# A change to a kernel

A Trainium2 kernel in raw Bass. Each change is traced through the code before it is run; then its result is given, and at the end why.

## The inputs

From the reference program:

~~~python
kernel_name = 'mk_adaln_d1_jaxref_r8_e8f9ed'
~~~

The reference program's inputs, by name, type and shape:

~~~text
L0_attn_x: float32 [8, 256, 128]
L0_attn_W_qkv: float32 [384, 128]
L0_attn_W_o: float32 [128, 128]
L0_ffn_W1: float32 [128, 512]
L0_ffn_b1: float32 [512]
L0_ffn_W2: float32 [512, 128]
L0_ffn_b2: float32 [128]
L0_ffn_ln_gamma: float32 [128]
L0_ffn_ln_beta: float32 [128]
L0_ffn_Wr: float32 [128, 8]
L0_ffn_br: float32 [8]
L0_c: float32 [8, 128]
L0_wmod: float32 [128, 768]
~~~

## The kernel

This version passes the check below. Parts that the changes do not touch are left out, as marked.

~~~python
from contextlib import ExitStack
import math
import numpy as np
import concourse.bass as bass
from concourse import mybir
F32 = mybir.dt.float32
BF16 = mybir.dt.bfloat16
U32 = mybir.dt.uint32
ALU = mybir.AluOpType
ACT = mybir.ActivationFunctionType
AX = mybir.AxisListType
P = 128
B, S, D = 8, 256, 128
NH, HD = 16, 8
NBLK = S // P
FF = 512
NC = FF // P
NE = 8
G = 4
HG = NH // G
NPART = 3
R_PROD = NPART * NPART * HD
R_BIAS = 6
R_MAX = 2
R_S = R_PROD + R_BIAS
R_E = R_S + R_MAX
M_LAG, E_LAG = 7, 12
SEL0 = 4
AT_N1, AT_T, AT_QK, AT_SPLIT, AT_LO, AT_V = 0, 1, 2, 3, 4, 4
AT_NMT = M_LAG + G
AT_OT, AT_Y = E_LAG + G + 1, E_LAG + G + 2
NBITS = 31
NEG = -1.0e30
EPS = 1e-5
ROTS = 3
K_STAT = int(P * FF * 0.1 / 2)
K_B1 = int(FF * 0.1 / 2)
K_B2 = int(D * 0.1 / 2)
ROWS_STEP, VEC_STEP, WO_STEP = 2, 3, 8
ROW_DMAS = 4
T_END = AT_Y + G * (B - 1) + 1
LN_STAT_AT = {37: 0, 41: 1, 43: 2}
LN_USE_AT = {38: 0, 42: 1, 44: 2}
LN_NEXT_AT = {39: 0, 43: 1, 45: 2}
W1_STEP, W2_STEP = 36, 40
B1_STEP, B2_STEP = 3, 7
FFN_STEP = E_LAG + B * G
assert SEL0 + NBITS < W1_STEP and AT_Y + G * 5 < 43
NPAIR = B // 2
POOL_SETS = 12
def adaln_block(nc, x, w_qkv, w_o, w1, b1, w2, b2, gamma, beta, wr, br, c, wmod,
                k_const, q_const, ident_c, mask_c, parts_dram, rows_dram, out):
    with ExitStack() as ctx:
        def sb(name, shape, dt=F32):
            return ctx.enter_context(nc.sbuf_tensor(name, shape, dt))
        def sem(name):
            return ctx.enter_context(nc.semaphore(name))
        x_all = sb("x_all", [P, B, NBLK, D])
        ident = sb("ident", [P, P])
        mask5 = sb("mask5", [P, HG + 1, P], BF16)
        ones_b = sb("ones_b", [P, P], BF16)
        wqkv_in = sb("wqkv_in", [P, 3, D])
        wo_in = sb("wo_in", [P, D])
# ... lines 64 to 92 left out
        rowt = sb("rowt", [B, 2, D])
        rows_bc = sb("rows_bc", [P, B, 4, D])
        st1 = sb("st1", [P, B * NBLK, 6])
        mv1 = sb("mv1", [P, B * NBLK, 2])
# ... lines 97 to 108 left out
        PT = sb("PT", [P, 2, 3, HG * P])
        U = sb("U", [P, 2, S])
        rden = sb("rden", [P, NBLK, HG])
        A = sb("A", [P, 2, NBLK, D])
        AT = sb("AT", [P, S])
# ... lines 114 to 134 left out
        pr = sb("pr", [P, 2, 2, 4])
        hid = sb("hid", [P, 2, NC, 4 * P])
        yt = sb("yt", [P, 2, 4, D])
        ob = sb("ob", [P, 2, 4, D])
# ... lines 139 to 144 left out
        banks = [ctx.enter_context(nc.psum_tensor(f"bank{i}", [P, 512], F32)) for i in range(8)]
        psS, psE, psO, psU, psQ, psX = banks[0:2], banks[2:4], banks[4], banks[5], banks[6], banks[7]
# ... lines 147 to 162 left out
        stored = [sem(f"stored{i}") for i in range(2)]
# ... lines 164 to 166 left out
        ROT = lambda b: b % ROTS
        def batch_at(t, offset):
            k = t - offset
            return k // G if k >= 0 and k % G == 0 and k // G < B else None
        def lo_at(t):
            return 0 if t == AT_SPLIT else batch_at(t, AT_LO) or None
        def lagged(t, lag):
            k = t - lag
            return (k // G, k % G, k) if 0 <= k < B * G else (None, None, None)
        def sel_bit(t):
            n = t - SEL0
            return n if 0 <= n < NBITS else None
        SETS = {}
        count = 0
# ... lines 181 to 186 left out
        def _(sp):
            sp.dma_start(c_in[:, :], c).then_inc(q["c_in"], 16)
            sp.dma_start(x_all[:, 0], x[0].rearrange("(i p) d -> p i d", p=P)).then_inc(x_in[0], 16)
            sp.dma_start(wmod_sb[:, :], wmod).then_inc(q["wmod_in"], 16)
            for b in range(1, 3):
                sp.dma_start(x_all[:, b], x[b].rearrange("(i p) d -> p i d", p=P)).then_inc(x_in[b], 16)
            sp.dma_start(w1_sb[:, :], w1).then_inc(q["w1_in"], 16)
            sp.dma_start(w2_sb[:, :, :], w2.rearrange("(c p) d -> p c d", p=P)).then_inc(q["w2_in"], 16)
            sp.dma_start(b1_bc[:, :], b1.partition_broadcast(P)).then_inc(q["bc_in"], 16)
            sp.dma_start(b2_bc[:, :], b2.partition_broadcast(P)).then_inc(q["bc_in"], 16)
            sp.dma_start(vecs[0:NC, :], b1.rearrange("(c p) -> c p", p=P)).then_inc(q["vec_in"], 16)
            for r, vec in enumerate((b2, gamma, beta)):
                sp.dma_start(vecs[NC + r:NC + r + 1, :], vec.rearrange("(a n) -> a n", a=1)).then_inc(q["vec_in"], 16)
            sp.dma_start(wr_sb[:, :], wr).then_inc(q["vec_in"], 16)
            sp.dma_start(br_bc[:, :], br.partition_broadcast(P)).then_inc(q["vec_in"], 16)
            def load_rest():
                for b in range(3, B):
                    sp.dma_start(x_all[:, b], x[b].rearrange("(i p) d -> p i d", p=P)).then_inc(x_in[b], 16)
                sp.wait_ge(q["dve_set"], SETS["rows"])
                sp.dma_start(rows_dram, rows[:, :, :]).then_inc(q["rows_out"], 16)
                sp.wait_ge(q["rows_out"], 16)
                for i in range(ROW_DMAS):
                    bs = slice(i * B // ROW_DMAS, (i + 1) * B // ROW_DMAS)
                    sp.dma_start(rows_bc[:, bs].rearrange("p b r d -> p (b r d)"),
                                 rows_dram[bs].rearrange("b r d -> (b r d)").partition_broadcast(P)).then_inc(rows_in[i], 16)
            def stack(b):
                i = b % 2
                sp.wait_ge(q["split_done"], b + 1)
                sp.dma_start(parts_dram[b, 0:6].rearrange("s p t -> p s t"), part8[:, i]).then_inc(part_w[i], 16)
                sp.dma_start(parts_dram[b, 6:8].rearrange("s p t -> p s t"), part8[:, i, 3:5]).then_inc(part_w[i], 16)
                if b >= ROTS:
                    sp.wait_ge(q["e_done"], 3 * G * (b - ROTS + 1))
                sp.wait_ge(part_w[i], 32 * (b // 2 + 1))
                rowsz = NPART * HD
                for r in range(3):
                    sp.dma_start(Qs[rowsz * r:rowsz * (r + 1), ROT(b)],
                                 parts_dram[b, 0:3].rearrange("s (d h) t -> (s d) h t", d=HD)).then_inc(stack_in[ROT(b)], 16)
                    sp.dma_start(Ks[rowsz * r:rowsz * (r + 1), ROT(b)],
                                 parts_dram[b, 3 + r:6 + r].rearrange("s (d h) t -> (s d) h t", d=HD)).then_inc(stack_in[ROT(b)], 16)
            def mrows(b):
                sp.wait_ge(q["nmlo_done"], b + 1)
                sp.dma_start(Qs[R_S:R_S + 1, ROT(b)], nmT[:, b % 2, 0, :]).then_inc(mrow_in[b % 2], 16)
                sp.dma_start(Qs[R_S + 1:R_E, ROT(b)], nmT[:, b % 2, 1, :]).then_inc(mrow_in[b % 2], 16)
            for t in range(T_END):
                b = batch_at(t, AT_NMT)
                if b is not None:
                    mrows(b)
                b = lo_at(t)
                if b is not None:
                    stack(b)
                    if b == 0:
                        load_rest()
            for p in range(NPAIR):
                sp.wait_ge(q["ob_done"], p + 1)
                sp.dma_start(out[2 * p:2 * p + 2].rearrange("b (i t) d -> t (b i) d", t=P), ob[:, p % 2]).then_inc(stored[p % 2], 16)
            for s in stored:
                sp.wait_ge(s, 16 * NPAIR // 2)
        @block.gpsimd
        def _(gp):
            gp.memset(ones_b[:, :], 1.0).then_inc(q["pool_set"], 1)
            gp.memset(mhalf[:, :], -0.5).then_inc(q["pool_set"], 1)
            for i in range(4):
                gp.memset(Vx[:, i], 1.0).then_inc(q["pool_set"], 1)
            gp.memset(beta_w[:, :], 1.0).then_inc(q["pool_set"], 1)
            for col, k in enumerate((K_STAT - 1, P * FF - K_STAT,
                                     2 * (P * FF - K_STAT) - P * FF, 2 * (K_STAT - 1) - P * FF)):
                gp.memset(ktab[:, col:col + 1], float(k)).then_inc(q["pool_set"], 1)
            def rstd(n0, n1_, k):
                gp.wait_ge(q["ln_stat"], k)
                gp.tensor_scalar(ve1[:, n0:n1_], mv1[:, n0:n1_, 1], EPS, None, op0=ALU.add).then_inc(q["pool_self"], 1)
                gp.wait_ge(q["pool_self"], k)
                gp.tensor_tensor(rs1[:, n0:n1_], ve1[:, n0:n1_], mhalf[:, n0:n1_], op=ALU.pow).then_inc(q["ln_rstd"], 1)
            own = [B]
            def deviation(ready, p, ve, mv, rs, done):
                ks = slice(4 * p, 4 * p + 4)
                own[0] += 1
                gp.wait_ge(q[ready], p + 1)
                gp.tensor_scalar(ve[:, ks], mv[:, ks, 1], EPS, None, op0=ALU.add).then_inc(q["pool_self"], 1)
                gp.wait_ge(q["pool_self"], own[0])
                gp.tensor_tensor(rs[:, ks], ve[:, ks], mhalf[:, ks], op=ALU.pow).then_inc(q[done], 1)
            def second_ln(p):
                deviation("ln2_stat", p, ve1, mv1, rs1, "ln2_rstd")
            def router_ln(p):
                deviation("ln3_stat", p, ve3, mv3, rs3, "ln3_rstd")
            def c_exp(p):
                gp.wait_ge(q["logit_done"], p + 1)
                gp.tensor_tensor(ex[:, :, :], eul[:, :, :], lg[:, :, :], op=ALU.pow).then_inc(q["ex_done"], 1)
# ... lines 274 to 276 left out
            def rot(a):
                return a.rearrange("r (h t) -> r h t", h=NH).unsqueeze(1).broadcast_to([a.shape[0], ROTS, NH, S])
            gp.dma_start(Qs[R_PROD:R_S], rot(q_const)).then_inc(q["const_in"], 16)
            gp.dma_start(Ks[R_PROD:R_E], rot(k_const)).then_inc(q["const_in"], 16)
            gp.dma_start(mask5[:, :, :], mask_c.rearrange("p (h k) -> p h k", h=HG + 1)).then_inc(q["const_in"], 16)
            for t in range(T_END):
                if sel_bit(t) is not None:
# ... lines 284 to 288 left out
                b = batch_at(t, AT_QK)
                if b is not None and b + 1 < B:
                    rstd(NBLK * (b + 1), NBLK * (b + 2), b + 2)
                b, g, e = lagged(t, E_LAG)
                if b is not None:
                    for j in range(3):
                        gp.wait_ge(q["exp_done"], 3 * e + j + 1)
                        if j == 0:
                            v = PT[:, e % 2, 0].rearrange("p (h q) -> p h q", h=HG)
                        else:
                            v = PT[:, e % 2, j].rearrange("p (h q) -> p h q", h=2)[:, :, 0:P]
                        gp.affine_select(out=v, in_=v, compare_op=ALU.is_ge, fill=0.0, base=0,
# ... lines 301 to 303 left out
                if t - 1 in LN_NEXT_AT:
                    router_ln(LN_NEXT_AT[t - 1])
            for p in range(NPAIR):
                c_exp(p)
                if p == 0:
# ... lines 309 to 311 left out
        def _(act):
# ... lines 313 to 317 left out
            def exp_unit(t, j):
                b, g, e = lagged(t, E_LAG)
                if b is None:
                    return
                u = 3 * e + j
                act.wait_ge(q["e_done"], u + 1)
                if e >= 2 and j == 0:
                    act.wait_ge(q["pv_done"], e - 1)
                act.activation(PT[:, e % 2, j], psE[u % 2][:, :], ACT.Exp).then_inc(q["exp_done"], 1)
            def sign_mask(n, col, w):
                if n is None:
                    return
                act.wait_ge(q["cand_done"], n + 1)
                if n:
                    act.wait_ge(q["cnt_done"], n)
                act.activation(msk[:, col], w[:, :], ACT.Sign, bias=cand[:, col:col + 1].bitcast(F32),
                               scale=-(1.0 - 2.0 ** -24)).then_inc(q["m_act"], 1)
            def c_act_h(p):
                act.wait_ge(q["h2T_psum"], p + 1)
                if p >= 2:
                    act.wait_ge(q["f1_done"], 4 * 2 * (p - 1))
                    act.wait_ge(q["lgT_done"], p - 1)
                act.activation(h2T[:, p % 2], (psE[1] if p else psX)[:, :], ACT.Copy).then_inc(q["h2T_done"], 1)
            def c_act_l(p):
                act.wait_ge(q["lgT_done"], p + 1)
                if p:
                    act.wait_ge(q["lg_psum"], p)
                act.activation(lgT[:, :], psQ[0:NE, :], ACT.Copy).then_inc(q["lgT_out"], 1)
            def gelus(n):
                p, w = n // 2, n % 2
                for ch in range(NC):
                    act.wait_ge(q["f1_done"], 4 * n + ch + 1)
                    if n >= 2 and ch == 0:
                        act.wait_ge(q["f2_done"], n - 1)
                    if n == 1 and ch == 0:
                        act.wait_ge(q["b1p_done"], 1)
                    bias = b1p[:, ch:ch + 1] if w else cols[:, ch:ch + 1]
                    act.activation(hid[:, n % 2, ch, :], psF[(4 * n + ch) % 3][:, :], ACT.Gelu_apprx_tanh,
                                   bias=bias).then_inc(q["gelu_done"], 1)
            for t in range(T_END):
# ... lines 358 to 365 left out
                if b is not None:
                    act.wait_ge(q["nmT_done"], b + 1)
                    if b >= 2:
                        act.wait_ge(mrow_in[b % 2], 32 * (b // 2))
                    act.activation(nmT[:, b % 2, 0, :], psX[0:NH, 0:S], ACT.Copy).then_inc(q["nmhi_done"], 1)
                b = batch_at(t, AT_OT)
                if b is not None:
                    act.wait_ge(q["at_done"], b + 1)
                    if b:
                        act.wait_ge(q["y_done"], b)
                    act.activation(AT[:, :], psX[:, 0:S], ACT.Copy).then_inc(q["at_out"], 1)
                b = batch_at(t, AT_V)
                if b is not None:
# ... lines 379 to 390 left out
                if b is not None:
                    act.wait_ge(q["pv_done"], e + 1)
                    if e >= 2:
                        act.wait_ge(q["ut_done"], e - 1)
                    act.activation(U[:, e % 2], psO[:, 0:S], ACT.Copy).then_inc(q["u_done"], 1)
                exp_unit(t, 2)
                b = batch_at(t, AT_T)
# ... lines 398 to 423 left out
        def _(pe):
# ... lines 425 to 437 left out
            last.then_inc(q["pe_set"], 1)
            mm(psE[1][0:B, 0:512], c_s[:, :], wmod_sb[:, 2 * D:6 * D], start=True, stop=True).then_inc(q["pe_set"], 1)
            def vectors():
                pe.wait_ge(q["vec_in"], 16 * 6)
                tr(psS[1][:, 0:NC + 3], vecs[:, :], ident[0:NC + 3, 0:NC + 3]).then_inc(q["pe_set"], 1)
            def router_sums():
                pe.wait_ge(q["pool_set"], POOL_SETS)
                pe.wait_ge(q["dve_set"], SETS["beta"])
                mm(psO[:, 0:NE], beta_w[:, :], wrg[:, :], start=True, stop=True)
                mm(psO[:, NE:2 * NE], woTg[:, 0, :], wr_sb[:, :], start=True, stop=True).then_inc(q["pe_set"], 1)
            def s_unit(t, j):
                b, g, m = lagged(t, M_LAG)
                if b is None:
                    return
                u, r, bank = 3 * m + j, ROT(b), psS[(3 * m + j) % 2]
                if m == 0 and j == 0:
                    pe.wait_ge(q["const_in"], 16 * 3)
                    pe.wait_ge(q["dve_set"], SETS["all"])
                if g == 0 and j == 0:
                    pe.wait_ge(stack_in[r], 96 * (b // ROTS + 1))
                if u >= 2:
                    pe.wait_ge(q["max_done"], u - 1)
                if j == 0:
                    mm(bank[:, :], mask5[:, HG, :], mask5[:, 0:HG, :].rearrange("p h k -> p (h k)"), start=True, stop=False, skip_group_check=True)
                    for i in range(HG):
                        h = HG * g + i
                        last = mm(bank[:, i * P:(i + 1) * P], Qs[0:R_S, r, h, 0:P], Ks[0:R_S, r, h, 0:P],
                                  start=False, stop=True, skip_group_check=True)
                else:
                    mm(bank.rearrange("p (h k) -> p h k", h=2)[:, :, P:S], mask5[:, HG, :], mask5[:, 0:2, :],
                       start=True, stop=False, skip_group_check=True)
                    for i in range(2):
                        h = HG * g + 2 * (j - 1) + i
                        last = mm(bank[:, i * S:(i + 1) * S], Qs[0:R_S, r, h, P:S], Ks[0:R_S, r, h, :],
                                  start=False, stop=True, skip_group_check=True)
                last.then_inc(q["s_done"], 1)
            def e_unit(t, j):
                b, g, e = lagged(t, E_LAG)
                if b is None:
                    return
                u, r, bank = 3 * e + j, ROT(b), psE[(3 * e + j) % 2]
                if g == 0 and j == 0:
                    pe.wait_ge(mrow_in[b % 2], 32 * (b // 2 + 1))
                if u >= 2:
                    pe.wait_ge(q["exp_done"], u - 1)
                if j == 0:
                    for i in range(HG):
                        h = HG * g + i
                        last = mm(bank[:, i * P:(i + 1) * P], Ks[0:R_E, r, h, P:S], Qs[0:R_E, r, h, P:S],
                                  start=True, stop=True, skip_group_check=True)
                else:
                    for i in range(2):
                        h = HG * g + 2 * (j - 1) + i
                        last = mm(bank[:, i * S:(i + 1) * S], Ks[0:R_E, r, h, 0:P], Qs[0:R_E, r, h, :],
                                  start=True, stop=True, skip_group_check=True)
                last.then_inc(q["e_done"], 1)
            def pv(t):
                b, g, e = lagged(t, E_LAG + 1)
                if b is None:
                    return
                pe.wait_ge(q["sel_done"], 3 * e + 3)
                if g == 0:
                    pe.wait_ge(q["v_out"], b + 1)
                if e:
                    pe.wait_ge(q["u_done"], e)
                pt0 = PT[:, e % 2, 0].rearrange("p (h q) -> p h q", h=HG)
                for i in range(HG):
                    h = HG * g + i
                    mm(psO[32 * i:32 * i + 32, 0:S], Vx[:, b % 4, 0, h, :],
                       PT[:, e % 2, 1 + i // 2, (i % 2) * S:(i % 2 + 1) * S], start=True, stop=False,
                       skip_group_check=True)
                for i in range(HG):
                    h = HG * g + i
                    last = mm(psO[32 * i:32 * i + 32, P:S], Vx[:, b % 4, 1, h, :], pt0[:, i, :],
                              start=False, stop=True, skip_group_check=True)
                last.then_inc(q["pv_done"], 1)
            def ut(t):
                b, g, e = lagged(t, E_LAG + 1)
                if b is None:
                    return
                pe.wait_ge(q["u_done"], e + 1)
                if e:
                    pe.wait_ge(q["a_done"], e)
                for i in range(NBLK):
                    last = tr(psU[:, i * P:(i + 1) * P], U[:, e % 2, i * P:(i + 1) * P], ident[:, :])
                last.then_inc(q["ut_done"], 1)
            free_x = [None]
            def claim_x(reader):
                if free_x[0]:
                    pe.wait_ge(*free_x[0])
                free_x[0] = reader
            def c_pe_h(p):
                pe.wait_ge(q["h2_done"], p + 1)
                if p:
                    pe.wait_ge(q["h2T_done"], p)
                else:
                    claim_x((q["h2T_done"], 1))
                for i in range(4):
                    last = tr((psE[1] if p else psX)[:, i * P:(i + 1) * P], h2[:, p, i, :], ident[:, :])
                last.then_inc(q["h2T_psum"], 1)
            def c_pe_l(p):
                pe.wait_ge(q["h2T_done"], p + 1)
                if p:
                    pe.wait_ge(q["lgT_out"], p)
                mm(psQ[0:NE, :], wrg[:, :], h2T[:, p % 2], start=True, stop=True).then_inc(q["lgT_done"], 1)
            def c_pe_t(p):
                pe.wait_ge(q["lgT_out"], p + 1)
                claim_x((q["lg_read"], p + 1))
                for i in range(4):
                    last = tr(psX[:, i * NE:(i + 1) * NE], lgT[:, i * P:(i + 1) * P], ident[0:NE, 0:NE])
                last.then_inc(q["lg_psum"], 1)
            def f1(n):
                p, w = n // 2, n % 2
                wt = w1p if w else w1_sb
                if w == 0:
                    pe.wait_ge(q["h2T_done"], p + 1)
                if n == 1:
                    pe.wait_ge(q["pert_done"], 1)
                for ch in range(NC):
                    k = 4 * n + ch
                    if k == 0:
                        pe.wait_ge(q["max_done"], 3 * G * B)
                        pe.wait_ge(q["exp_done"], 3 * G * B)
                    if k >= 3:
                        pe.wait_ge(q["gelu_done"], k - 2)
                    mm(psF[k % 3][:, :], wt[:, ch * P:(ch + 1) * P], h2T[:, p % 2], start=True, stop=True).then_inc(q["f1_done"], 1)
            def f2(n):
                p, w = n // 2, n % 2
                wt, bank = (w2p, psU) if w else (w2_sb, psO)
                if p:
                    pe.wait_ge(q["y_read"], n - 1)
                if n == 1:
                    pe.wait_ge(q["pert_done"], 2)
                pe.wait_ge(q["gelu_done"], 4 * (n + 1))
                for i in range(4):
                    for ch in range(NC):
                        last = mm(bank[:, i * P:(i + 1) * P], hid[:, n % 2, ch, i * P:(i + 1) * P], wt[:, ch, :],
                                  start=(ch == 0), stop=(ch == NC - 1), skip_group_check=True)
                last.then_inc(q["f2_done"], 1)
            def count(n):
                if n is None:
                    return
                pe.wait_ge(q["m_dve"], n + 1)
                pe.wait_ge(q["m_act"], 2 * n + 2)
                pe.wait_ge(q["m_pool"], n + 1)
                claim_x((q["cnt_out"], n + 1))
                for col in range(4):
                    for ch in range(NC):
                        last = mm(psX[:, col * NC + ch:col * NC + ch + 1], msk[:, col, ch * P:(ch + 1) * P],
                                  ones_b[:, 0:1], start=True, stop=True, skip_group_check=True)
                last.then_inc(q["cnt_done"], 1)
            def total(n):
                if n is None:
                    return
                claim_x((q["cond_done"], n + 1))
                for ch in range(NC):
                    last = mm(psX[:, 0:4], ones_b[:, :], cnt[:, :, ch], start=(ch == 0), stop=(ch == NC - 1))
                last.then_inc(q["tot_done"], 1)
            for t in range(T_END):
                n = sel_bit(t)
                if t == B2_STEP + 3:
                    pe.wait_ge(q["b2m_done"], 1)
                    claim_x((q["b2p_done"], 1))
                    mm(psX[:, 0:2 * P], ones_b[:, :], b2m.rearrange("p a d -> p (a d)"), start=True, stop=True).then_inc(q["b2rank"], 1)
                b = batch_at(t, AT_NMT)
                if b is not None:
                    pe.wait_ge(q["max_done"], 3 * G * (b + 1))
                    claim_x((q["nmlo_done"], b + 1))
                    for i in range(NBLK):
                        last = tr(psX[0:NH, i * P:(i + 1) * P], nmax[:, b % 2, i, :], ident[:, :])
                    last.then_inc(q["nmT_done"], 1)
                b = batch_at(t, AT_V)
                if b is not None:
                    claim_x((q["v_out"], b + 1))
                    for i in range(NBLK):
                        last = mm(psX[:, i * P:(i + 1) * P], h1T[:, b % 2, i * P:(i + 1) * P], wvT[:, :], start=True, stop=True)
                    last.then_inc(q["v_done"], 1)
                b = batch_at(t, AT_OT)
                if b is not None:
                    pe.wait_ge(q["a_done"], G * (b + 1))
                    claim_x((q["at_out"], b + 1))
                    for i in range(NBLK):
                        last = tr(psX[:, i * P:(i + 1) * P], A[:, b % 2, i, :], ident[:, :])
                    last.then_inc(q["at_done"], 1)
                b = batch_at(t, AT_Y)
                if b is not None:
                    pe.wait_ge(q["wog_done"], b + 1)
                    claim_x((q["x2_done"], b + 1))
                    for i in range(NBLK):
                        last = mm(psX[:, i * P:(i + 1) * P], AT[:, i * P:(i + 1) * P], woTg[:, b, :], start=True, stop=True)
                    last.then_inc(q["y_done"], 1)
                s_unit(t, 0)
                e_unit(t, 0)
                s_unit(t, 1)
                e_unit(t, 1)
                pv(t)
                count(n)
                s_unit(t, 2)
                total(n)
                e_unit(t, 2)
                ut(t)
                b = batch_at(t, AT_T)
                if b is not None:
                    pe.wait_ge(q["n1_done"], b + 1)
                    if b == 0:
                        pe.wait_ge(q["dve_set"], SETS["silu"])
                    else:
                        pe.wait_ge(q["res_done"], b)
                    for i in range(NBLK):
                        last = tr(psQ[:, i * P:(i + 1) * P], n1[:, b % 2, i, :], ident[:, :])
                    last.then_inc(q["t_done"], 1)
                b = batch_at(t, AT_QK)
                if b is not None:
                    pe.wait_ge(q["h1_done"], b + 1)
                    for a in range(2):
                        last = mm(psQ[:, a * S:(a + 1) * S], wqkT[:, a, :], h1T[:, b % 2], start=True, stop=True)
                    last.then_inc(q["qk_done"], 1)
                if t == VEC_STEP - 1:
# ... lines 656 to 663 left out
            c_pe_t(0)
            for n in range(1, 2 * NPAIR + 1):
                if n < 2 * NPAIR:
                    f1(n)
                if n % 2 == 0 and n // 2 < NPAIR:
                    c_pe_t(n // 2)
                if n % 2 and (n + 1) // 2 < NPAIR:
                    c_pe_h((n + 1) // 2)
                f2(n - 1)
                if n % 2 and (n + 1) // 2 < NPAIR:
                    c_pe_l((n + 1) // 2)
        @block.vector
        def _(v):
            ve = nc.vector
            own = [0]
            def then_self(inst):
                own[0] += 1
                inst.then_inc(q["dve_self"], 1)
                v.wait_ge(q["dve_self"], own[0])
            def absolute(dst, src):
                return ve.tensor_scalar(dst.bitcast(U32), src.bitcast(U32), 0x7FFFFFFF, None, op0=ALU.bitwise_and)
            def ln1(b):
                v.wait_ge(x_in[b], 16)
                for i in range(NBLK):
                    last = ve.bn_stats(st1[:, 2 * b + i, :], x_all[:, b, i, :])
                then_self(last)
                for i in range(NBLK):
                    last = ve.bn_aggr(mv1[:, 2 * b + i, :], st1[:, 2 * b + i, :])
                last.then_inc(q["ln_stat"], 1)
            ln1(0)
            ds = lambda inst: inst.then_inc(q["dve_set"], 1)
            v.wait_ge(q["act_set"], 1)
            ds(ve.tensor_scalar(c_e[:, :], c_e[:, :], 1.0, None, op0=ALU.add))
            v.wait_ge(q["dve_set"], SETS["sil1"])
            ds(ve.reciprocal(c_e[:, :], c_e[:, :]))
# ... lines 699 to 723 left out
            def vector_columns():
                v.wait_ge(q["pe_set"], 5)
                ds(ve.tensor_copy(cols[:, :], psS[1][:, 0:NC + 3]))
                v.wait_ge(q["dve_set"], SETS["cols"])
                ds(ve.tensor_scalar(wrg[:, :], wr_sb[:, :], cols[:, NC + 1:NC + 2], None, op0=ALU.mult))
                ds(ve.tensor_copy(woTg[:, 0, :], cols[:, NC + 2:NC + 3].broadcast_to([P, P])))
            def router_constants():
                v.wait_ge(q["pe_set"], 6)
                ds(ve.tensor_copy(gsum[:, 0:NE], psO[:, 0:NE]))
                ds(ve.tensor_tensor(gsum[:, NE:2 * NE], psO[:, NE:2 * NE], br_bc[:, :], op=ALU.add))
                v.wait_ge(q["pool_set"], POOL_SETS)
            def or_next(dst, n):
                bit = 1 << (NBITS - 1 - n)
                ve.tensor_scalar(dst[:, 0:2], cur[:, 0:2], bit, None, op0=ALU.bitwise_or)
                return ve.tensor_scalar(dst[:, 2:4], cur[:, 2:4], bit - 1, None, op0=ALU.bitwise_or)
            def first_cand():
                then_self(ve.memset(cur[:, :], 0))
                v.wait_ge(q["act_set"], 3)
                then_self(or_next(cand, 0))
                or_next(nxt, 1).then_inc(q["cand_done"], 1)
            def dve_mask(n):
                v.wait_ge(q["cand_done"], n + 1)
                ve.tensor_scalar(msk[:, 0], w1a[:, :], cand[:, 0:1].bitcast(F32), None, op0=ALU.is_lt).then_inc(q["m_dve"], 1)
            def settle(n, between):
                bit = NBITS - 1 - n
                v.wait_ge(q["tot_done"], n + 1)
                ve.tensor_tensor(cond[:, :], psX[:, 0:4], ktab[:, :], op=ALU.is_le).then_inc(q["cond_done"], 1)
                between()
                v.wait_ge(q["cond_done"], n + 1)
# ... lines 753 to 764 left out
            def maxima(t, j):
                b, g, m = lagged(t, M_LAG)
                if b is None:
                    return
                if g == 0 and j == 0 and b >= 2:
                    v.wait_ge(q["nmT_done"], b - 1)
                v.wait_ge(q["s_done"], 3 * m + j + 1)
                bank = psS[(3 * m + j) % 2]
                if j == 0:
                    ve.tensor_reduce(nmax[:, b % 2, 0, HG * g:HG * (g + 1)], bank.rearrange("p (h k) -> p h k", h=HG),
                                     axis=AX.X, op=ALU.max, negate=True).then_inc(q["max_done"], 1)
                else:
                    h = HG * g + 2 * (j - 1)
                    ve.tensor_reduce(nmax[:, b % 2, 1, h:h + 2], bank.rearrange("p (h k) -> p h k", h=2),
                                     axis=AX.X, op=ALU.max, negate=True).then_inc(q["max_done"], 1)
            def second_stats(p):
                xp = x_all[:, 2 * p:2 * p + 2].rearrange("p b i d -> p (b i) d")
                v.wait_ge(q["x2_done"], 2 * p + 2)
                for i in range(4):
                    last = ve.bn_stats(st1[:, 4 * p + i, :], xp[:, i, :])
                then_self(last)
                for i in range(4):
                    last = ve.bn_aggr(mv1[:, 4 * p + i, :], st1[:, 4 * p + i, :])
                last.then_inc(q["ln2_stat"], 1)
            def second_use(p):
                xp = x_all[:, 2 * p:2 * p + 2].rearrange("p b i d -> p (b i) d")
                v.wait_ge(q["ln2_rstd"], p + 1)
                for i in range(4):
                    k = 4 * p + i
                    last = ve.tensor_scalar(n2[:, i, :], xp[:, i, :], mv1[:, k, 0:1], rs1[:, k:k + 1],
                                            op0=ALU.subtract, op1=ALU.mult)
                then_self(last)
                for i in range(ROW_DMAS):
                    v.wait_ge(rows_in[i], 16)
                for r, src in ((2, n2), (3, h2[:, p])):
                    for k in range(2):
                        ks = slice(2 * k, 2 * k + 2)
                        last = ve.tensor_tensor(h2[:, p, ks, :], src[:, ks, :],
                                                rows_bc[:, 2 * p + k, r, :].unsqueeze(1).broadcast_to([P, NBLK, D]),
                                                op=ALU.mult if r == 2 else ALU.add)
                    if r == 2:
                        then_self(last)
                last.then_inc(q["h2_done"], 1)
            def router_stats(p):
                v.wait_ge(q["h2_done"], p + 1)
                for i in range(4):
                    last = ve.bn_stats(st1[:, 4 * p + i, :], h2[:, p, i, :])
                then_self(last)
                for i in range(4):
                    last = ve.bn_aggr(mv3[:, 4 * p + i, :], st1[:, 4 * p + i, :])
                last.then_inc(q["ln3_stat"], 1)
            def router(p):
                ks = slice(4 * p, 4 * p + 4)
                e8 = lambda a: a.unsqueeze(2).broadcast_to([P, 4, NE])
                g8 = lambda a: a.unsqueeze(1).broadcast_to([P, 4, NE])
                v.wait_ge(q["ln3_stat"], p + 1)
                then_self(ve.tensor_tensor(lt[:, :, :], e8(mv3[:, ks, 0]), g8(gsum[:, 0:NE]), op=ALU.mult))
                v.wait_ge(q["lg_psum"], p + 1)
                ve.tensor_tensor(lg[:, :, :], psX[:, 0:4 * NE].rearrange("p (i e) -> p i e", i=4), lt[:, :, :],
                                 op=ALU.subtract).then_inc(q["lg_read"], 1)
                v.wait_ge(q["lg_read"], p + 1)
                v.wait_ge(q["ln3_rstd"], p + 1)
                then_self(ve.tensor_tensor(lg[:, :, :], lg[:, :, :], e8(rs3[:, ks]), op=ALU.mult))
                then_self(ve.tensor_tensor(lg[:, :, :], lg[:, :, :], g8(gsum[:, NE:2 * NE]), op=ALU.add))
                then_self(ve.tensor_reduce(lmax[:, :], lg[:, :, :], axis=AX.X, op=ALU.max))
                ve.tensor_tensor(lg[:, :, :], lg[:, :, :], e8(lmax[:, :]), op=ALU.subtract).then_inc(q["logit_done"], 1)
                v.wait_ge(q["ex_done"], p + 1)
                ve.tensor_reduce(esum[:, :], ex[:, :, :], axis=AX.X, op=ALU.add)
                then_self(ve.tensor_reduce(esum1[:, :], ex[:, :, 1:NE], axis=AX.X, op=ALU.add))
                then_self(ve.reciprocal(esum[:, :], esum[:, :]))
                ve.tensor_tensor(pr[:, p % 2, 0, :], ex[:, :, 0], esum[:, :], op=ALU.mult)
                then_self(ve.tensor_tensor(pr[:, p % 2, 1, :], esum1[:, :], esum[:, :], op=ALU.mult))
                if p:
                    v.wait_ge(q["ob_done"], p)
                for w in range(2):
                    last = ve.tensor_tensor(yt[:, w], (b2p_bc if w else b2_bc)[:, :].unsqueeze(1).broadcast_to([P, 4, D]),
                                            pr[:, p % 2, w, :].unsqueeze(2).broadcast_to([P, 4, D]), op=ALU.mult)
                then_self(last)
                then_self(ve.tensor_tensor(yt[:, 1], yt[:, 1], yt[:, 0], op=ALU.add))
            def combine(n):
                p, w = n // 2, n % 2
                bank = (psU if w else psO).rearrange("p (i d) -> p i d", i=4)
                v.wait_ge(q["f2_done"], n + 1)
                for i in range(4):
                    last = ve.scalar_tensor_tensor(yt[:, w, i], bank[:, i], pr[:, p % 2, w, i:i + 1], yt[:, 1 - w, i],
                                                   op0=ALU.mult, op1=ALU.add)
                last.then_inc(q["y_read"], 1)
                v.wait_ge(q["y_read"], n + 1)
                if w:
                    for k in range(2):
                        bs = slice(2 * k, 2 * k + 2)
                        last = ve.tensor_tensor(yt[:, 1, bs], yt[:, 1, bs],
                                                rows_bc[:, 2 * p + k, 1, :].unsqueeze(1).broadcast_to([P, NBLK, D]), op=ALU.mult)
                    if p >= 2:
                        v.wait_ge(stored[p % 2], 16 * (p // 2))
                    then_self(last)
                    ve.tensor_tensor(ob[:, p % 2], yt[:, 1], x_all[:, 2 * p:2 * p + 2].rearrange("p b i d -> p (b i) d"),
                                     op=ALU.add).then_inc(q["ob_done"], 1)
            def perturb(w, a, top, bot, dst):
                t0, t1 = msk[:, 0], msk[:, 1]
                then_self(ve.tensor_scalar(t0, a, top.bitcast(F32), None, op0=ALU.is_ge))
                then_self(ve.scalar_tensor_tensor(t1, a, bot.bitcast(F32), t0, op0=ALU.is_le, op1=ALU.is_gt))
                then_self(ve.tensor_tensor(t1, t1, t0, op=ALU.subtract))
                then_self(ve.scalar_tensor_tensor(dst, w, 0.8, t1, op0=ALU.mult, op1=ALU.mult))
                ve.tensor_tensor(dst, dst, w, op=ALU.add).then_inc(q["pert_done"], 1)
            def tiers(low, high, w, dst, tmp, k, done):
                then_self(ve.tensor_scalar(tmp, high, float(k - 1), None, op0=ALU.is_le))
                then_self(ve.scalar_tensor_tensor(dst, low, float(k - 1), tmp, op0=ALU.is_le, op1=ALU.is_gt))
                then_self(ve.tensor_tensor(dst, dst, tmp, op=ALU.subtract))
                then_self(ve.scalar_tensor_tensor(dst, w, 0.8, dst, op0=ALU.mult, op1=ALU.mult))
                ve.tensor_tensor(dst, dst, w, op=ALU.add).then_inc(q[done], 1)
            def b1_ranks(ch):
                if ch == 0:
                    v.wait_ge(q["bc_in"], 32)
                    absolute(colsa[:, :], cols[:, :])
                    then_self(absolute(b1a[:, :], b1_bc[:, :]))
                for k, op in enumerate((ALU.is_lt, ALU.is_gt)):
                    last = ve.tensor_scalar(yt[:, k].rearrange("p i d -> p (i d)"), b1a[:, :], colsa[:, ch:ch + 1], None,
                                            op0=op, op1=ALU.add, accum_out=rank[:, k, ch:ch + 1])
                then_self(last)
            def perturb_b1():
                tiers(rank[:, 0, :], rank[:, 1, :], cols[:, 0:NC], b1p[:, :], rtmp[:, :], K_B1, "b1p_done")
                then_self(absolute(b2a[:, :], b2_bc[:, :]))
                for k, op in enumerate((ALU.is_gt, ALU.is_lt)):
                    last = ve.tensor_scalar(b2m[:, k], b2a[:, :], colsa[:, NC:NC + 1], None, op0=op)
                last.then_inc(q["b2m_done"], 1)
            def perturb_b2():
                v.wait_ge(q["b2rank"], 1)
                tiers(psX[:, 0:P], psX[:, P:2 * P], b2_bc[:, :], b2p_bc[:, :], b2t[:, :], K_B2, "b2p_done")
            for t in range(T_END):
                n = sel_bit(t)
# ... lines 896 to 900 left out
                if b is not None:
                    v.wait_ge(q["nmhi_done"], b + 1)
                    ve.tensor_tensor(nmT[:, b % 2, 1, :], psX[0:NH, 0:S], nmT[:, b % 2, 0, :], op=ALU.subtract).then_inc(q["nmlo_done"], 1)
                b = batch_at(t, AT_Y)
                if b is not None:
                    v.wait_ge(q["y_done"], b + 1)
                    ve.tensor_tensor(x_all[:, b], x_all[:, b], psX[:, 0:S].rearrange("p (i d) -> p i d", i=NBLK),
                                     op=ALU.add).then_inc(q["x2_done"], 1)
                if t == B2_STEP + 3:
                    perturb_b2()
                maxima(t, 1)
                if n is not None:
                    v.wait_ge(q["cnt_done"], n + 1)
                    ve.tensor_copy(cnt.rearrange("p a c -> p (a c)"), psX[:, 0:4 * NC]).then_inc(q["cnt_out"], 1)
                maxima(t, 2)
                b, g, e = lagged(t, E_LAG + 1)
                def reciprocals():
                    if b is not None:
                        v.wait_ge(q["ut_done"], e + 1)
                        ve.reciprocal(rden[:, :, :], psU[:, 0:S].rearrange("p (i h r) -> p i h r", i=NBLK, h=HG)[:, :, :, HD]
                                      ).then_inc(q["rd_done"], 1)
                if n is not None:
                    settle(n, reciprocals)
                else:
                    reciprocals()
                if b is not None:
                    v.wait_ge(q["rd_done"], e + 1)
                    if g == 0 and b >= 2:
                        v.wait_ge(q["at_done"], b - 1)
                    pu = psU[:, 0:S].rearrange("p (i h r) -> p i h r", i=NBLK, h=HG)
                    ve.tensor_tensor(A[:, b % 2, :, HG * HD * g:HG * HD * (g + 1)].rearrange("p i (h d) -> p i h d", h=HG),
                                     pu[:, :, :, 0:HD], rden[:, :, :].unsqueeze(3).broadcast_to([P, NBLK, HG, HD]),
                                     op=ALU.mult).then_inc(q["a_done"], 1)
                b = batch_at(t, AT_SPLIT)
                if b is not None:
# ... lines 936 to 949 left out
                if b is not None:
# ... lines 951 to 953 left out
                    for i in range(NBLK):
                        k = 2 * b + i
                        last = ve.tensor_scalar(n1[:, b % 2, i, :], x_all[:, b, i, :], mv1[:, k, 0:1], rs1[:, k:k + 1],
                                                op0=ALU.subtract, op1=ALU.mult)
                    last.then_inc(q["n1_done"], 1)
                b = batch_at(t, AT_T)
                if b is not None and b + 1 < B:
                    ln1(b + 1)
                if t == ROWS_STEP:
                    make_rows()
                if t == VEC_STEP:
                    vector_columns()
                if t == VEC_STEP + 1:
                    router_constants()
                b = t - WO_STEP
                if 0 <= b < B:
                    v.wait_ge(rows_in[b * ROW_DMAS // B], 16)
                    ve.tensor_tensor(woTg[:, b, :], woT[:, :], rows_bc[:, b, 0, :], op=ALU.mult).then_inc(q["wog_done"], 1)
                if t == W1_STEP:
                    perturb(w1_sb[:, :], w1a[:, :], cur[:, 2:3], cur[:, 0:1], w1p[:, :])
                if t == W2_STEP:
                    flat = lambda a: a.rearrange("p c d -> p (c d)")
                    perturb(flat(w2_sb), w2a[:, :], cur[:, 1:2], cur[:, 3:4], flat(w2p))
                if 0 <= t - B1_STEP < NC:
                    b1_ranks(t - B1_STEP)
                if t == B2_STEP:
                    perturb_b1()
                for steps, work in ((LN_NEXT_AT, router_stats), (LN_STAT_AT, second_stats), (LN_USE_AT, second_use)):
                    if t in steps:
                        work(steps[t])
            router(0)
            second_stats(NPAIR - 1)
            second_use(NPAIR - 1)
            router_stats(NPAIR - 1)
            for n in range(2 * NPAIR):
                combine(n)
                if n % 2 and n // 2 + 1 < NPAIR:
                    router(n // 2 + 1)
def slopes():
    start = 2 ** (-2 ** (-(math.log2(NH) - 3)))
    return np.asarray([start * start ** i for i in range(NH)], np.float32)
def bf16_bits(a):
    return (np.ascontiguousarray(a, np.float32).view(np.uint32) >> 16).astype(np.uint16)
def constants():
    rest = slopes()
    sp = []
    for _ in range(3):
        part = (rest.view(np.uint32) & 0xFFFF0000).view(np.float32)
        sp.append(part)
        rest = rest - part
    pos = np.arange(S, dtype=np.float32)
    kc = np.ones((R_BIAS + R_MAX, NH, S), np.float32)
    qc = np.zeros((R_BIAS, NH, S), np.float32)
    for i in range(3):
        kc[i] = sp[i][:, None]
        qc[i] = pos[None, :]
        kc[3 + i] = pos[None, :]
        qc[3 + i] = -sp[i][:, None]
    above = np.where(np.arange(P)[None, :] > np.arange(P)[:, None], NEG, 0.0)
# ... lines 1013 to 1015 left out
_INS = [("L0_attn_x", "x"), ("L0_attn_W_qkv", "w_qkv"), ("L0_attn_W_o", "w_o"), ("L0_ffn_W1", "w1"), ("L0_ffn_b1", "b1"),
        ("L0_ffn_W2", "w2"), ("L0_ffn_b2", "b2"), ("L0_ffn_ln_gamma", "gamma"), ("L0_ffn_ln_beta", "beta"),
        ("L0_ffn_Wr", "wr"), ("L0_ffn_br", "br"), ("L0_c", "c"), ("L0_wmod", "wmod")]
def kernel(**inputs):
# ... lines 1020 to 1024 left out
    args = [nc.dram_tensor(n, a.shape, mybir.dt.from_np(a.dtype), kind="ExternalInput").ap() for n, a in arrays.items()]
    parts = nc.dram_tensor("parts", [B, 8, P, S], BF16, kind="Internal").ap()
    rows = nc.dram_tensor("rows_out", [B, 4, D], F32, kind="Internal").ap()
    out = nc.dram_tensor("out_0", [B, S, D], F32, kind="ExternalOutput").ap()
    args = [a.bitcast(BF16) if a.dtype == mybir.dt.uint16 else a for a in args]
    adaln_block(nc, *args, parts, rows, out)
    r = run_bass_kernel_spmd(nc, [arrays], core_ids=[0])
    return r.results[0]["out_0"]
~~~

## The check

Each version is built for the chip and then run in the instruction-level simulator with its race detector on. The run must end, and the outputs must be finite and agree with the reference within bounds. A version can fail by a data race, a semaphore race, a deadlock, NaN or inf, wrong values, a read of memory that it has not written, or a refusal by the build. The simulator fills memory that was never written with NaN and refuses most reads of bytes that still belong to an earlier tile.

## Change 1, to the kernel above

~~~diff
--- before.py
+++ after.py
@@ -37,6 +37,7 @@
 K_B1 = int(FF * 0.1 / 2)
 K_B2 = int(D * 0.1 / 2)
 ROWS_STEP, VEC_STEP, WO_STEP = 2, 3, 8
+WARM = (12, 44)
 ROW_DMAS = 4
 T_END = AT_Y + G * (B - 1) + 1
 LN_STAT_AT = {37: 0, 41: 1, 43: 2}
@@ -574,6 +575,9 @@
                         last = mm(bank[:, i * P:(i + 1) * P], hid[:, n % 2, ch, i * P:(i + 1) * P], wt[:, ch, :],
                                   start=(ch == 0), stop=(ch == NC - 1), skip_group_check=True)
                 last.then_inc(q["f2_done"], 1)
+            def keep_warm(k):
+                for _ in range(k):
+                    mm(psU[:, S:2 * S], ones_b[:, :], mask5[:, 0:2, :].rearrange("p h k -> p (h k)"), start=True, stop=True, skip_group_check=True)
             def count(n):
                 if n is None:
                     return
@@ -631,6 +635,8 @@
                 s_unit(t, 1)
                 e_unit(t, 1)
                 pv(t)
+                if WARM[0] <= t < WARM[1]:
+                    keep_warm(4)
                 count(n)
                 s_unit(t, 2)
                 total(n)
~~~

### Trace

1. The hunks. Hunk 1 adds the constant `WARM = (12, 44)`. Hunk 2 adds `keep_warm(k)`: k matmuls into `psU[:, S:2 * S]` (columns 256 to 511 of bank 5), stationary `ones_b`, moving `mask5[:, 0:2, :]`, with no wait and no increment. Hunk 3 calls `keep_warm(4)` on the tensor queue at steps 12 to 43, between `pv(t)` and `count(n)`.

2. Are the operands legal and written? `ones_b` is [128,128] BF16 and the moving view is [128, 256] BF16. The output is 256 fp32 columns, half a bank, so the one-bank limit holds. `mask5` arrives with `const_in`, which `s_unit` waits for at m == 0, step 7. `ones_b` is a Pool memset, and `router_sums` contains `pe.wait_ge(q["pool_set"], POOL_SETS)`. Its call site is not printed, but router_constants() at step 4 waits for its result, and the mask counts wait on that setup chain. No unwritten operand appears. Entries of -1e30 summed over at most 128 rows stay finite in fp32.

3. Does `start=True` spoil an accumulation? The Trainium skill's PSUM page says such a matmul clears the has_written bits of the whole bank, not its data. The other bank 5 user in this loop is `ut`, made of transposes that accumulate nothing. `f2` uses `psU` only after the loop, on the same queue. The values survive.

4. Who reads bank 5? In vector step t, `reciprocals` waits `v.wait_ge(q["ut_done"], e + 1)` and reads `psU[:, 0:S]`; then the A multiply reads `pu` and increments `a_done`. Here e = t - 13. Before the change, every tensor write to the bank in the loop stood behind `if e: pe.wait_ge(q["a_done"], e)` in `ut`. The new write stands before `ut(t)`, so that wait comes too late for it.

5. First trips. At t = 12, `ut` has not run and the vector engine has not read the bank. At t = 13, `keep_warm` precedes the first `ut` (e = 0), so there is still no reader. `ut(13)` then fills columns 0 to 255 and raises `ut_done` to 1, which releases the vector reads of step 13.

6. Trip t = 14: does an earlier wait in tensor step 14 cover those reads? The batch steps do not fire: 14 - 11, 14 - 4, 14 - 17 and 14 - 18 hit no batch. `s_unit(14, 0)` has u = 21 and waits `max_done` 20; `s_unit(14, 1)` has u = 22 and waits 21, which is `maxima(13, 2)`. On the vector queue that reduce precedes `settle(n, reciprocals)`, so neither read of step 13 is covered.

7. The other waits at t = 14. `e_unit(14, 1)` has u = 7 and waits `exp_done` 6, the exponentials of step 13. `pv(14)` has e = 1 and waits `sel_done` 6 and `u_done` 1. These come from ScalarE and Pool work of step 13 or before; the candidates that work can depend on come from vector step 12. `claim_x` is not called before `keep_warm` here. Even its pending reader, `cond_done`, is raised before `between()` runs the reciprocals. Parts of settle and the Pool loop are left out, but the printed waits carry no `a_done` dependency.

8. A middle trip and the last. At t = 17 the OT block waits `a_done` 4, which covers e = 3 of vector step 16, so that trip happens to be ordered. At t = 18, AT_Y claims the bank `psX`, not `psU`; `a_done` 5 is awaited only in `ut(18)`. At t = 43 no batch step, `s_unit` or `sel_bit` is active, and `pv(43)` waits on sel and u only, so the reads of step 42 are open too.

9. Do disjoint columns excuse it? Columns 256 to 511 against 0 to 255 share no bytes. The PSUM page states that a TensorE write and a VectorE read in the same bank and 32-partition quadrant collide whatever the columns, and that the hardware does not arbitrate. Both accesses span all four quadrants of bank 5.

10. Could the new matmuls deadlock or upset a semaphore? They carry neither a wait nor an increment, so counts are unchanged.

11. Weighing: operands, values and semaphores close. The unordered pair remaining is the `keep_warm` write of step 14 against the reciprocal and A reads of step 13 on bank 5, repeated in most later trips. The forecast is a PSUM bank conflict reported as a data race, the doubt being whether the detector judges by bank or by bytes.

Verdict before the run: it fails with a data race (chance of passing: 13 in 100).

### Result

The version failed with a data race.

~~~text
PsumBankConflict: PSUM bank conflict (core 0): PE WRITE(bank5) and the earlier DVE READ(bank5) both use PSUM bank 5, partitions 0-31, and nothing orders them: the earlier instruction is DVE instruction #182 and engine PE is only synchronized with DVE instructions through #174.
Prior Instruction I-4256 : DVE TensorTensor wait:S[rd_done]>=1 out=[dt.float32@A_set:[[512, 128], [128, 2], [1, 32]]] in=[dt.float32@bank5_set:[[512, 128], [32, 8], [1, 8]], dt.float32@rden_set:[[8, 128], [1, 8], [0, 8]]] op=AluOpType.mult  update:S[a_done]++1
Current Instruction I-1769 :  PE Matmult out=[dt.float32@bank5_set+256:[[512, 128], [1, 256]]] in=[dt.bfloat16@mask5_set:[[640, 128], [1, 256]], dt.bfloat16@ones_b_set:[[128, 128], [1, 128]]] start_tensor_calc=True stop_tensor_calc=True tile_size=(128, 128) tile_position=(0, 0) 
~~~

## Trying a fix

Step 6 found this: DVE #182, the A multiply behind `rd_done` 1, reads bank 5, while PE, synchronized through #174, writes columns 256 on. A repair can put `a_done` t - 13 before `keep_warm`; a wait at the call keeps its place and needs no other bank.

~~~diff
--- before.py
+++ after.py
@@ -637,4 +637,6 @@
                 pv(t)
                 if WARM[0] <= t < WARM[1]:
+                    if t > E_LAG + 1:
+                        pe.wait_ge(q["a_done"], t - E_LAG - 1)
                     keep_warm(4)
                 count(n)
~~~

At t = 14 the wait asks for 1, at t = 43 for 30, each reached by vector step t - 1, whose multiply needs only tensor work already issued. `ut(t)` asks for the same count, so no deadlock should arise. Steps 12 and 13 have no earlier reader in the loop, and later reads wait for `ut_done`. What remains is left-out use of `psU` during setup, a small risk, since the message first appeared after those trips. Chance of passing: 93 in 100.

The patched version passed the check.

The pass confirms that the added wait orders the writes after the earlier reads; the patched version was not run on a chip. The fault is cured. Up to step 38 `s_unit(t, 2)` waited already for the first maximum of step t, whose call is left out; if it stands in vector step t, it follows the preceding multiply on the vector queue, and `e_unit(t, 2)` comes after it on the tensor queue. From step 39 on `s_unit` does nothing, and the added wait is what keeps `e_unit(t, 2)` behind that multiply, except at step 41, where the OT block already waits `a_done` 28. The matmuls could instead go inside `ut`, between its wait and its transposes. The forecast's "needs only tensor work" is too narrow: the vector queue also waits for ScalarE at `v.wait_ge(q["nmhi_done"], b + 1)`.

## Why change 1 failed

Before the change, `if e: pe.wait_ge(q["a_done"], e)` in `ut` protected bank 5, ahead of the transposes that rewrite it.

The rule is the PSUM page's, and the checker applies it: a TensorE write and a VectorE access in one bank and 32-partition quadrant conflict even at disjoint columns. By that page an overlap on a chip raises `PSUM_COLLISION` and mostly gives the reader wrong data, so harm is possible whenever the two overlap.

The trace in hindsight. The forecast of the trace was right. Steps 6, 7 and 9 decided it: the first two by looking for an earlier wait in tensor step 14 that covers the reads, the last by supplying the bank rule.

Step 4 overreaches in "every tensor write to the bank in the loop stood behind": `ut` runs for e = 0 to 31, and the `if e:` leaves e = 0 without the wait, so 31 of 32 calls stood behind it. No printed line had read the bank by then.

Step 11's doubt, bank or bytes, is settled: the checker reports a conflict although the columns are disjoint. Step 2 on `ones_b`, step 5 on a bank not yet read, and step 7 on candidates from vector step 12 rested partly on left-out lines. The patched version showed no second fault.

To carry over. When matmuls are added to an idle part of a PSUM bank, look for another engine's reads and writes anywhere in that bank and quadrant, and check that each is ordered against the new matmuls. For an earlier access, a wait that covers its completion, directly or through other work, must stand before the new matmuls on the tensor queue, not merely before the next transposes. A later access must wait for the matmuls, as the reads here do through `ut_done`.
